# A change to a kernel

A Trainium2 kernel in raw Bass. Each change is traced through the code before it is run; then its result is given, and at the end why.

## The inputs

The reference program's inputs, by name, type and shape:

~~~text
x: float32 [64, 64, 128]
ctx_1024: float32 [64, 64, 128]
mask_Bx1xSxS2_ik1: int32 [64, 1, 64, 64]
L0_xattn_Wq: float32 [128, 1024]
L0_xattn_bq: float32 [1024]
L0_xattn_Wk: float32 [128, 1024]
L0_xattn_bk: float32 [1024]
L0_xattn_Wv: float32 [128, 1024]
L0_xattn_bv: float32 [1024]
L0_xattn_Wu: float32 [1024, 128]
L0_xattn_bu: float32 [128]
L0_ffn_Wq: float32 [16, 8, 128]
L0_ffn_bq: float32 [16, 8]
L0_ffn_Wk: float32 [16, 8, 128]
L0_ffn_bk: float32 [16, 8]
L0_ffn_Wv: float32 [16, 8, 128]
L0_ffn_bv: float32 [16, 8]
L0_ffn_We: float32 [8, 128, 128]
L0_ffn_be: float32 [8, 128]
L0_ffn_Wsw: float32 [8, 128]
L0_ffn_bsw: float32 [8]
L0_ffn_gamma: float32 [128]
L0_ffn_beta: float32 [128]
L1_xattn_Wv: float32 [128, 128]
L1_xattn_bv: float32 [128]
L1_xattn_Wk: float32 [128, 128]
L1_xattn_bk: float32 [128]
L1_xattn_Wq: float32 [128, 128]
L1_xattn_bq: float32 [128]
L1_xattn_Wo: float32 [128, 128]
L1_xattn_bo: float32 [128]
L1_ffn_W_gate: float32 [128, 8]
L1_ffn_W_in: float32 [8, 128, 512]
L1_ffn_b_in: float32 [8, 512]
L1_ffn_W_out: float32 [8, 512, 128]
L1_ffn_b_out: float32 [8, 128]
~~~

## The kernel

This version passes the check below. Parts that the changes do not touch are left out, as marked.

~~~python
from contextlib import ExitStack
import concourse.bass as bass
from concourse import mybir
F32 = mybir.dt.float32
BF16 = mybir.dt.bfloat16
I32 = mybir.dt.int32
U32 = mybir.dt.uint32
ALU = mybir.AluOpType
ACT = mybir.ActivationFunctionType
AX = mybir.AxisListType
P = 128
BATCHES, SEQ, D = 64, 64, 128
TILES = BATCHES * SEQ // P
PER_TILE = P // SEQ
HEADS = 16
CHUNKS = HEADS // 2
PAIRS = CHUNKS // 2
HK = 64
WIDE = HEADS * HK
HD = D // HEADS
EXPERTS = 8
CAPACITY = int(1.2 * BATCHES * SEQ / EXPERTS)
MLP = 512
BLOCKS = MLP // P
# ... lines 25 to 28 left out
VCOL = 2 * HD + 1
DMA = 16
class Tile:
    def __init__(self, pair, odd, count=TILES):
        self.pair, self.odd, self.count = pair, odd, count
        self.index = pair * 2 + odd if odd else pair * 2
    def back(self, lag):
        at = self.odd - lag
        return Tile(self.pair + at // 2 if at // 2 else self.pair, at % 2, self.count)
# ... lines 38 to 40 left out
def wait(eng, sem, value):
    if not isinstance(value, int) or value > 0:
        eng.wait_ge(sem, value)
def apart(eng):
    eng.nop(nofuse=True)
def over_tiles(eng, step, lag, count=TILES):
# ... lines 47 to 65 left out
    def ps(self, name, shape, dt=F32):
        return self.ctx.enter_context(self.nc.psum_tensor(f"{self.tag}_{name}_ps", shape, dt))
    def sem(self, name):
        self.semaphores.append(self.nc.alloc_semaphore(name=f"{self.tag}_{name}"))
        return self.semaphores[-1]
def many(ap, n, axis=2):
    ap = ap.unsqueeze(axis)
    shape = list(ap.shape)
    shape[axis] = n
    return ap.to_broadcast(shape)
# ... lines 76 to 79 left out
        x, ident, eps_pow = keep["x"], keep["ident"], keep["eps_pow"]
# ... lines 81 to 84 left out
        bq = m.sb("bq", [P, CHUNKS])
        bk = m.sb("bk", [P, CHUNKS])
# ... lines 87 to 95 left out
        xc_t = m.sb("xc_t", [P, 2, 2, P])
# ... lines 97 to 105 left out
        out_t = m.sb("out_t", [P, 2, PAIRS, 2, PER_TILE, SEQ])
# ... lines 107 to 110 left out
        up_ps = m.ps("up", [P, 512])
# ... lines 112 to 128 left out
        v_filled = m.sem("v_filled")
# ... lines 130 to 132 left out
        scored = m.sem("scored")
# ... lines 134 to 142 left out
        out_t_done = m.sem("out_t_done")
        up_done = m.sem("up_done")
        x_done = m.sem("x_done")
# ... lines 146 to 187 left out
            def turn_in(t):
                pe.wait_ge(xn_done, t.index + 1)
                pe.wait_ge(ctx_loaded[t.odd], (t.pair + 1) * DMA)
                wait(pe, xc_done, t.index)
                pe.transpose(norm_ps[:, 0:P], xn[:, t.odd, :], ident[:, :])
                pe.transpose(norm_ps[:, P:2 * P], ctx_in[:, t.odd, :], ident[:, :]).then_inc(turned_in, 1)
# ... lines 194 to 212 left out
            def project_v(t, half):
                pe.wait_ge(q_done if half == 0 else k_done, t.index * 2 + 2)
                last = pe.matmul(proj_ps[half][:, :, :], xc_t[:, t.odd, 1, :], wv[:, half * 512:half * 512 + 512],
                                 start=True, stop=True)
                last.then_inc(v_filled, 1)
# ... lines 218 to 226 left out
            def turn_prob(t):
                pe.wait_ge(prob_done, t.index + 1)
                wait(pe, out_t_done, t.index)
                for b in range(PER_TILE):
                    for c in range(PAIRS):
                        h = b * CHUNKS + 2 * c
                        last = pe.transpose(turn_ps[:, b, c * P:(c + 1) * P], prob[:, t.odd, h:h + 2, :], ident[:, :])
                last.then_inc(prob_turned, 1)
# ... lines 235 to 244 left out
            def up(t):
                pe.wait_ge(out_t_done, t.index + 1)
                wait(pe, x_done, t.index)
                for n in range(PAIRS * 2):
                    last = pe.matmul(up_ps[:, 0:D], out_t[:, t.odd, n // 2, n % 2, :, :], wu[:, n // 2, n % 2, :],
                                     start=(n == 0), stop=(n == PAIRS * 2 - 1))
                last.then_inc(up_done, 1)
# ... lines 252 to 278 left out
            def bring_prob(t):
                act.wait_ge(prob_turned, t.index + 1)
                wait(act, mixed, t.index - 1)
                act.copy(prob_t[:, t.odd, :, :, :], turn_ps[:, :, :]).then_inc(prob_t_done, 1)
# ... lines 283 to 302 left out
            def exponent(t):
                act.wait_ge(shifted, t.index + 1)
                act.activation(expo[:, t.odd, :, :], expo[:, t.odd, :, :], ACT.Exp, scale=HK ** -0.5).then_inc(exp_done, 1)
# ... lines 306 to 312 left out
            def bring_in(t):
                act.wait_ge(turned_in, t.index + 1)
                wait(act, v_filled, 2 * t.index - 2)
                act.copy(xc_t[:, t.odd, :, :], norm_ps[:, 0:2 * P]).then_inc(xc_done, 1)
# ... lines 317 to 353 left out
            def normalize(t):
                dve.wait_ge(rstd_done, t.index + 1)
                wait(dve, turned_in, t.index - 1)
                dve.tensor_scalar(xn[:, t.odd, :], x[:, t.index, :], mean_var[:, t.odd, 0:1],
                                  rstd[:, t.odd:t.odd + 1], ALU.subtract, ALU.mult).then_inc(xn_done, 1)
# ... lines 359 to 370 left out
            def shift(t):
                dve.wait_ge(scored, t.index + 1)
                s = score_ps[:, :, :].rearrange("p b (c k) -> p (b c) k", k=SEQ)
                dve.tensor_reduce(top[:, t.odd, :], s, AX.X, ALU.max).then_inc(top_done, 1)
                dve.wait_ge(top_done, t.index + 1)
                wait(dve, prob_done, t.index - 1)
                dve.tensor_tensor(expo[:, t.odd, :, :], s, many(top[:, t.odd, :], SEQ), ALU.subtract).then_inc(shifted, 1)
# ... lines 378 to 382 left out
            def residual(t):
                dve.wait_ge(up_done, t.index + 1)
                dve.wait_ge(x_biased, t.index + 1)
                dve.tensor_tensor(x[:, t.index, :], up_ps[:, 0:D], x[:, t.index, :], ALU.add).then_inc(x_done, 1)
# ... lines 387 to 423 left out
def routed_attention(nc, dram, keep):
    ctx = ExitStack()
    with ctx:
        m = Memory(nc, ctx, "rout")
        x, ident, eps_pow = keep["x"], keep["ident"], keep["eps_pow"]
        w_in = m.sb("w_in", [P, 3 + EXPERTS, D])
        w_t = m.sb("w_t", [P, 3 + EXPERTS, D])
        wsw_in = m.sb("wsw_in", [EXPERTS, D])
        wsw_t = m.sb("wsw_t", [P, EXPERTS])
        bq = m.sb("bq", [P, 1])
        bk = m.sb("bk", [P, 1])
# ... lines 435 to 438 left out
        be = m.sb("be", [P, EXPERTS * D])
        be_parts = m.sb("be_parts", [96, EXPERTS * D], BF16)
        be_ones = m.sb("be_ones", [96, P], BF16)
        head_of = m.sb("head_of", [P, HEADS])
# ... lines 443 to 451 left out
        e_now = m.sb("e_now", [P, 2, D])
        e_all = m.sb("e_all", [P, TILES, D])
        e_t = m.sb("e_t", [P, 2, P])
        qk = m.sb("qk", [P, 2, 2, P])
# ... lines 456 to 464 left out
        hid_t = m.sb("hid_t", [P, 2, P])
# ... lines 466 to 491 left out
        small_ps = m.ps("small", [P, 512])
        qkv_ps = m.ps("qkv", [P, 4, P])
        score_ps = m.ps("score", [P, PER_TILE, CHUNKS * SEQ])
        turn_ps = m.ps("turn", [P, PER_TILE, 512])
        exp_ps = m.ps("exp", [P, EXPERTS, D])
# ... lines 497 to 502 left out
        rstd_done, e_done, e_kept = m.sem("rstd_done"), m.sem("e_done"), m.sem("e_kept")
        e_turned, e_t_done = m.sem("e_turned"), m.sem("e_t_done")
        qk_filled, v_filled = m.sem("qk_filled"), m.sem("v_filled")
        qk_done, v_done = m.sem("qk_done"), m.sem("v_done")
        q_block_done, scored, masked = m.sem("q_block_done"), m.sem("scored"), m.sem("masked")
# ... lines 508 to 510 left out
        hid_turned, hid_t_done, routed = m.sem("hid_turned"), m.sem("hid_t_done"), m.sem("routed")
        experts_done, parts_done = m.sem("experts_done"), m.sem("parts_done")
        logit_done, best_done, place_done = m.sem("logit_done"), m.sem("best_done"), m.sem("place_done")
        less_done, sum_done, chosen_done = m.sem("less_done"), m.sem("sum_done"), m.sem("chosen_done")
        counted, order_done, position_done = m.sem("counted"), m.sem("order_done"), m.sem("position_done")
        kept_done, route_done, gate_done = m.sem("kept_done"), m.sem("route_done"), m.sem("gate_done")
        pick_done, pass_done = m.sem("pick_done"), m.sem("pass_done")
        weight_done, seen_done = m.sem("weight_done"), m.sem("seen_done")
        y_done, z_pre_done, z_done = m.sem("y_done"), m.sem("z_pre_done"), m.sem("z_done")
        z_stats_done, z_mean_done, z_var_done = m.sem("z_stats_done"), m.sem("z_mean_done"), m.sem("z_var_done")
        z_rstd_done, zn_done, zg_done = m.sem("z_rstd_done"), m.sem("zn_done"), m.sem("zg_done")
        xb_done, x_done = m.sem("xb_done"), m.sem("x_done")
# ... lines 523 to 539 left out
        def _(pe):
# ... lines 541 to 560 left out
            def turn_prob(t):
# ... lines 562 to 568 left out
            def mix(t):
                pe.wait_ge(prob_t_done, t.index + 1)
                pe.wait_ge(v_done, t.index + 1)
                for b in range(PER_TILE):
                    for c in range(PAIRS):
                        at = (b * PAIRS + c) * 2 * VCOL
                        last = pe.matmul(turn_ps[:, 0, at:at + 2 * VCOL], prob_t[:, t.odd, b, c, :],
                                         v_block[:, t.odd, b, c, :, :], start=True, stop=True)
# ... lines 577 to 596 stand in the diff
                pe.matmul(small_ps[:, 264:264 + EXPERTS], upto[:, :], chosen_b[:, :], start=True, stop=False)
                pe.matmul(small_ps[:, 264:264 + EXPERTS], ones[:, :], seen[:, :], start=False, stop=True).then_inc(counted, 1)
# ... lines 599 to 604 stand in the diff
                wait(pe, v_done, t.index)
                pe.matmul(qkv_ps[:, 0, :], w_t[:, 0, :], e_t[:, t.odd, :], start=True, stop=True)
                pe.matmul(qkv_ps[:, 1, :], w_t[:, 1, :], e_t[:, t.odd, :], start=True, stop=True).then_inc(qk_filled, 1)
            def project_v(t):
                pe.wait_ge(qk_done, t.index + 1)
# ... lines 610 to 617 stand in the diff
                    turn_prob(three)
# ... lines 619 to 633 stand in the diff
            for n in range(3):
                lo, hi = 4 * n, min(4 * n + 4, 3 + EXPERTS)
                act.wait_ge(w_turned, n + 1)
                act.copy(w_t[:, lo:hi, :], small_ps[:, 0:(hi - lo) * P]).then_inc(w_done, 1)
            act.wait_ge(w_turned, 4)
            act.copy(wsw_t[:, :], small_ps[:, 0:EXPERTS]).then_inc(w_done, 1)
            act.wait_ge(loaded, LOADS * DMA)
# ... lines 641 to 647 stand in the diff
                wait(act, mixed, t.index - 1)
                act.copy(prob_t[:, t.odd, :, :, :], turn_ps[:, :, :]).then_inc(prob_t_done, 1)
            def route_exp(t):
                act.wait_ge(less_done, t.index + 1)
                wait(act, route_done, t.index)
                act.activation(e_logit[:, :], logit[:, :], ACT.Exp, bias=less_best[:, :],
                               accum_out=e_sum[:, :]).then_inc(sum_done, 1)
            def exponent(t):
                act.wait_ge(shifted, t.index + 1)
# ... lines 657 to 663 stand in the diff
                last.then_inc(parts_done, 1)
            def bring_in(t):
# ... lines 666 to 671 stand in the diff
                act.activation(qk[:, t.odd, 0, :], qkv_ps[:, 0, :], ACT.Identity, bias=bq[:, :])
                act.activation(qk[:, t.odd, 1, :], qkv_ps[:, 1, :], ACT.Identity, bias=bk[:, :]).then_inc(qk_done, 1)
            def bring_v(t):
                act.wait_ge(v_filled, t.index + 1)
                wait(act, mixed, t.index - 1)
                for b in range(PER_TILE):
                    for p in range(2):
                        frm = qkv_ps[b * SEQ:(b + 1) * SEQ, 2, :].rearrange("k (c p m) -> k c p m", p=2, m=2 * HD)[:, :, p, :]
# ... lines 680 to 702 stand in the diff
            dve.memset(be_parts[:, :], 0.0).then_inc(be_step, 1)
            dve.memset(be_ones[:, :], 1.0).then_inc(be_step, 1)
# ... lines 705 to 707 left out
            for p in range(2):
                dve.memset(v_block[p * SEQ:(p + 1) * SEQ, :, :, :, p, 2 * HD:VCOL], 1.0).then_inc(be_step, 1)
            for n in range(3):
                row = slice(32 * n, 32 * n + 1)
                dve.tensor_copy(be_parts[row, :], be[row, :]).then_inc(be_step, 1)
# ... lines 713 to 717 left out
            def moments(t):
# ... lines 719 to 727 left out
            def normalize(t):
                dve.wait_ge(rstd_done, t.index + 1)
                wait(dve, e_turned, t.index - 1)
                wait(dve, e_kept, t.index - 1)
                dve.tensor_scalar(e_now[:, t.odd, :], x[:, t.index, :], mean_var[:, t.odd, 0:1],
                                  rstd[:, t.odd:t.odd + 1], ALU.subtract, ALU.mult).then_inc(e_done, 1)
            def mask(t):
# ... lines 735 to 738 left out
                dve.wait_ge(masked, t.index + 1)
                dve.tensor_reduce(top[:, t.odd, :], score[:, t.odd, :, :], AX.X, ALU.max).then_inc(top_done, 1)
            def route(t):
                dve.wait_ge(routed, t.index + 1)
                wait(dve, sum_done, t.index)
                dve.tensor_tensor(logit[:, :], small_ps[:, 256:256 + EXPERTS], bsw[:, :], ALU.add).then_inc(logit_done, 1)
# ... lines 745 to 748 left out
                dve.tensor_scalar(less_best[:, :], best[:, 0:1], -1.0, None, ALU.mult).then_inc(less_done, 1)
# ... lines 750 to 755 stand in the diff
                wait(dve, seen_done, t.index)
                dve.tensor_copy(chosen_b[:, :], chosen[:, :]).then_inc(chosen_done, 1)
            def admit(t):
                dve.wait_ge(counted, t.index + 1)
                dve.tensor_tensor(order[:, :], small_ps[:, 264:264 + EXPERTS], chosen[:, :], ALU.mult).then_inc(order_done, 1)
                dve.tensor_tensor(seen[:, :], seen[:, :], chosen_b[:, :], ALU.add).then_inc(seen_done, 1)
                dve.wait_ge(order_done, t.index + 1)
# ... lines 763 to 774 left out
            def take_hidden(t):
# ... lines 776 to 780 left out
                for b in range(PER_TILE):
                    for h in range(2):
                        rows = slice(h * SEQ, (h + 1) * SEQ)
                        to = hid_raw[b * SEQ:(b + 1) * SEQ, t.odd, :].rearrange("q (n h d) -> q n h d", h=2, d=HD)[:, :, h, :]
                        last = dve.tensor_tensor(to, sums[rows, b, :, h * HD:(h + 1) * HD],
                                                 many(share[rows, t.odd, b, :], HD), ALU.mult)
                last.then_inc(hid_raw_done, 1)
            def finish(t):
                dve.wait_ge(parts_done, t.index + 1)
# ... lines 790 to 792 left out
                dve.scalar_tensor_tensor(z_pre[:, :], hid[:, t.odd, :], pass_on[:, 0:1], y[:, :], ALU.mult,
# ... lines 794 to 799 stand in the diff
                dve.wait_ge(z_stats_done, t.index + 1)
# ... lines 801 to 804 left out
            def finish_scale(t):
                dve.wait_ge(z_rstd_done, t.index + 1)
                wait(dve, zg_done, t.index)
# ... lines 808 to 831 stand in the diff
            pool.memset(causal[:, :], 1.0).then_inc(masks_filled, 1)
# ... lines 833 to 837 left out
            pool.affine_select(out=head_of[:, :], in_=head_of[:, :], compare_op=ALU.is_ge, fill=0.0, base=0,
                               pattern=[[-HD, HEADS]], channel_multiplier=1).then_inc(masks_filled, 1)
# ... lines 840 to 852 left out
            def scale_root(t):
# ... lines 854 to 862 stand in the diff
                pool.tensor_tensor(expo[:, t.odd, :, :], score[:, t.odd, :, :], many(top[:, t.odd, :], SEQ),
                                   ALU.subtract).then_inc(shifted, 1)
            def spread_q(t):
                pool.wait_ge(qk_done, t.index + 1)
                wait(pool, scored, t.index - 1)
                for b in range(PER_TILE):
                    pool.tensor_tensor(q_block[:, t.odd, b, :, :], many(qk[:, t.odd, 0, b * SEQ:(b + 1) * SEQ], HEADS, 1),
                                       many(head_of[:, :], SEQ), ALU.mult).then_inc(q_block_done, 1)
            def bias_hidden(t):
                pool.wait_ge(hid_raw_done, t.index + 1)
# ... lines 873 to 883 stand in the diff
                pool.wait_ge(xb_done, t.index + 1)
# ... lines 885 to 904 stand in the diff
        m = Memory(nc, ctx, "mask")
        x, ident, eps_pow = keep["x"], keep["ident"], keep["eps_pow"]
        w_in = m.sb("w_in", [P, 4, D])
        w_t = m.sb("w_t", [P, 4, D])
        bq = m.sb("bq", [P, 1])
        bk = m.sb("bk", [P, 1])
        bv = m.sb("bv", [P, D])
        bo = m.sb("bo", [P, D])
        head_of = m.sb("head_of", [P, HEADS])
# ... lines 914 to 920 left out
        xc_t = m.sb("xc_t", [P, 2, 2, P])
        qk = m.sb("qk", [P, 2, 2, P])
# ... lines 923 to 929 left out
        out_raw = m.sb("out_raw", [P, 2, D])
# ... lines 931 to 941 stand in the diff
        w_turned, w_done, valid_done = m.sem("w_turned"), m.sem("w_done"), m.sem("valid_done")
        stats_done, mean_done, var_done = m.sem("stats_done"), m.sem("mean_done"), m.sem("var_done")
        rstd_done, xn_done, x_biased = m.sem("rstd_done"), m.sem("xn_done"), m.sem("x_biased")
        turned_in, xc_done = m.sem("turned_in"), m.sem("xc_done")
        qk_filled, v_filled = m.sem("qk_filled"), m.sem("v_filled")
        qk_done, v_done = m.sem("qk_done"), m.sem("v_done")
        q_block_done, scored, masked = m.sem("q_block_done"), m.sem("scored"), m.sem("masked")
        top_done, shifted, exp_done = m.sem("top_done"), m.sem("shifted"), m.sem("exp_done")
        prob_turned, prob_t_done, mixed = m.sem("prob_turned"), m.sem("prob_t_done"), m.sem("mixed")
        share_done, out_raw_done, out_done = m.sem("share_done"), m.sem("out_raw_done"), m.sem("out_done")
        out_turned, out_t_done, up_done, x_done = m.sem("out_turned"), m.sem("out_t_done"), m.sem("up_done"), m.sem("x_done")
# ... lines 953 to 973 left out
        def _(pe):
            pe.wait_ge(loaded, LOADS * DMA)
            for n in range(4):
                last = pe.transpose(norm_ps[:, n * P:n * P + P], w_in[:, n, :], ident[:, :])
            last.then_inc(w_turned, 1)
            pe.wait_ge(w_done, 1)
            pe.wait_ge(zeroed, 3)
            def scores(t):
                pe.wait_ge(q_block_done, 2 * t.index + 2)
                wait(pe, masked, 2 * t.index)
                for b in range(PER_TILE):
                    for c in range(CHUNKS):
                        last = pe.matmul(score_ps[:, b, c * SEQ:(c + 1) * SEQ], q_block[:, t.odd, b, 2 * c:2 * c + 2, :],
                                         qk[:, t.odd, 1, b * SEQ:(b + 1) * SEQ], start=True, stop=True)
                last.then_inc(scored, 1)
            def turn_prob(t):
# ... lines 990 to 996 left out
            def mix(t):
                pe.wait_ge(prob_t_done, t.index + 1)
                pe.wait_ge(v_done, t.index + 1)
                for b in range(PER_TILE):
                    for c in range(PAIRS):
                        at = (b * PAIRS + c) * 2 * VCOL
                        last = pe.matmul(turn_ps[:, 0, at:at + 2 * VCOL], prob_t[:, t.odd, b, c, :],
                                         v_block[:, t.odd, b, c, :, :], start=True, stop=True)
# ... lines 1005 to 1016 stand in the diff
                wait(pe, xc_done, t.index)
                pe.transpose(norm_ps[:, 0:P], xn[:, t.odd, :], ident[:, :])
# ... lines 1019 to 1048 stand in the diff
            act.wait_ge(w_turned, 1)
            act.copy(w_t[:, :, :], norm_ps[:, :]).then_inc(w_done, 1)
            act.wait_ge(loaded, LOADS * DMA)
            act.wait_ge(zeroed, 3)
# ... lines 1053 to 1059 stand in the diff
                act.copy(prob_t[:, t.odd, :, :, :], turn_ps[:, :, :]).then_inc(prob_t_done, 1)
            def exponent(t):
                act.wait_ge(shifted, t.index + 1)
                act.activation(expo[:, t.odd, :, :], expo[:, t.odd, :, :], ACT.Exp, scale=D ** -0.5).then_inc(exp_done, 1)
            def bring_in(t):
                act.wait_ge(turned_in, t.index + 1)
                wait(act, v_filled, t.index - 1)
                act.copy(xc_t[:, t.odd, :, :], norm_ps[:, 0:2 * P]).then_inc(xc_done, 1)
            def bring_qk(t):
# ... lines 1069 to 1098 stand in the diff
            dve.memset(v_block[:, :, :, :, :, :], 0.0).then_inc(zeroed, 1)
            dve.wait_ge(zeroed, 1)
            for p in range(2):
                dve.memset(v_block[p * SEQ:(p + 1) * SEQ, :, :, :, p, 2 * HD:VCOL], 1.0).then_inc(zeroed, 1)
# ... lines 1103 to 1105 left out
            def moments(t):
# ... lines 1107 to 1115 left out
            def normalize(t):
                dve.wait_ge(rstd_done, t.index + 1)
                wait(dve, turned_in, t.index - 1)
                dve.tensor_scalar(xn[:, t.odd, :], x[:, t.index, :], mean_var[:, t.odd, 0:1],
                                  rstd[:, t.odd:t.odd + 1], ALU.subtract, ALU.mult).then_inc(xn_done, 1)
            def mask(t):
# ... lines 1122 to 1131 left out
            def take_out(t):
                dve.wait_ge(mixed, t.index + 1)
                sums = turn_ps[:, 0, 0:PER_TILE * PAIRS * 2 * VCOL].rearrange("p (b n m) -> p b n m", b=PER_TILE, m=VCOL)
                dve.reciprocal(share[:, t.odd, :, :], sums[:, :, :, 2 * HD:VCOL].rearrange("p b n o -> p b (n o)")).then_inc(share_done, 1)
                dve.wait_ge(share_done, t.index + 1)
                wait(dve, out_done, t.index - 1)
                for b in range(PER_TILE):
                    for h in range(2):
                        rows = slice(h * SEQ, (h + 1) * SEQ)
                        to = out_raw[b * SEQ:(b + 1) * SEQ, t.odd, :].rearrange("q (n h d) -> q n h d", h=2, d=HD)[:, :, h, :]
                        last = dve.tensor_tensor(to, sums[rows, b, :, h * HD:(h + 1) * HD],
                                                 many(share[rows, t.odd, b, :], HD), ALU.mult)
                last.then_inc(out_raw_done, 1)
# ... lines 1145 to 1151 stand in the diff
                dve.tensor_tensor(q_block[:, t.odd, 1, :, :], many(qk[:, t.odd, 0, SEQ:P], HEADS, 1),
                                  many(head_of[:, :], SEQ), ALU.mult).then_inc(q_block_done, 1)
            def find_valid(t):
                wait(dve, masked, 2 * t.index - 2)
# ... lines 1156 to 1176 stand in the diff
            pool.wait_ge(masks_filled, 1)
            pool.affine_select(out=head_of[:, :], in_=head_of[:, :], compare_op=ALU.is_ge, fill=0.0, base=0,
                               pattern=[[-HD, HEADS]], channel_multiplier=1).then_inc(masks_filled, 1)
            pool.wait_ge(masks_filled, 2)
            pool.affine_select(out=head_of[:, :], in_=head_of[:, :], compare_op=ALU.is_ge, fill=0.0, base=HD - 1,
                               pattern=[[HD, HEADS]], channel_multiplier=-1).then_inc(masks_done, 1)
            pool.wait_ge(masks_done, 1)
            pool.wait_ge(loaded, LOADS * DMA)
            def shift(t):
                pool.wait_ge(top_done, t.index + 1)
                wait(pool, prob_turned, t.index - 1)
                pool.tensor_tensor(expo[:, t.odd, :, :], score[:, t.odd, :, :], many(top[:, t.odd, :], SEQ),
                                   ALU.subtract).then_inc(shifted, 1)
            def spread_q(t):
                pool.wait_ge(qk_done, t.index + 1)
                wait(pool, scored, t.index - 1)
                pool.tensor_tensor(q_block[:, t.odd, 0, :, :], many(qk[:, t.odd, 0, 0:SEQ], HEADS, 1),
                                   many(head_of[:, :], SEQ), ALU.mult).then_inc(q_block_done, 1)
            def scale_root(t):
                pool.wait_ge(var_done, t.index + 1)
                pool.tensor_tensor(rstd[:, t.odd:t.odd + 1], var_eps[:, t.odd:t.odd + 1], eps_pow[:, :],
                                   ALU.pow).then_inc(rstd_done, 1)
            def bias_x(t):
                pool.wait_ge(xn_done, t.index + 1)
                pool.tensor_tensor(x[:, t.index, :], x[:, t.index, :], bo[:, :], ALU.add).then_inc(x_biased, 1)
            def bias_out(t):
                pool.wait_ge(out_raw_done, t.index + 1)
# ... lines 1204 to 1221 stand in the diff
        rows = EXPERTS * BLOCKS + EXPERTS
        bias = m.sb("bias", [rows, P])
        rest = m.sb("rest", [rows, 2, P])
        part = m.sb("part", [rows, 3, P], BF16)
# ... lines 1226 to 1228 left out
        def _(sp):
            sp.dma_start(bias[0:EXPERTS * BLOCKS, :], dram["L1_ffn_b_in"].rearrange("x (c m) -> (x c) m", m=P)).then_inc(loaded, DMA)
            sp.dma_start(bias[EXPERTS * BLOCKS:rows, :], dram["L1_ffn_b_out"]).then_inc(loaded, DMA)
# ... lines 1232 to 1254 left out
def select_experts(nc, dram, keep):
    ctx = ExitStack()
    with ctx:
        m = Memory(nc, ctx, "sel")
        x, ident, eps_pow = keep["x"], keep["ident"], keep["eps_pow"]
# ... lines 1260 to 1277 left out
        which = m.sb("which", [P, 2, 8], U32)
# ... lines 1279 to 1297 left out
        index = m.sb("index", [P, SORTED])
# ... lines 1299 to 1317 left out
        order_done, seen_done, spread_done = m.sem("order_done"), m.sem("seen_done"), m.sem("spread_done")
# ... lines 1319 to 1356 left out
        def _(act):
            def step(t):
# ... lines 1359 to 1363 left out
                if two.live:
                    act.wait_ge(less_done, two.index + 1)
                    wait(act, share_done, two.index - 1)
                    act.activation(second[:, two.odd, :], best[:, two.odd, 1:2], ACT.Exp,
                                   bias=less_best[:, two.odd, :]).then_inc(second_done, 1)
# ... lines 1369 to 1389 left out
            def normalize(t):
                dve.wait_ge(rstd_done, t.index + 1)
                wait(dve, turned, t.index - 1)
                wait(dve, xn_copied, t.index - 1)
                dve.tensor_scalar(xn[:, t.odd, :], x[:, t.index, :], mean_var[:, t.odd, 0:1],
                                  rstd[:, t.odd:t.odd + 1], ALU.subtract, ALU.mult).then_inc(xn_done, 1)
# ... lines 1396 to 1536 left out
        ident, w_in, w_out, b_parts, table = (keep[n] for n in ("ident", "w_in", "w_out", "b_parts", "table"))
# ... lines 1538 to 1541 left out
        hid_t = m.sb("hid_t", [P, 2, BLOCKS, P])
# ... lines 1543 to 1551 left out
        hid_turned, hid_t_done, y_summed, y_done = m.sem("hid_turned"), m.sem("hid_t_done"), m.sem("y_summed"), m.sem("y_done")
# ... lines 1553 to 1636 left out
def combine(nc, dram, keep, out):
    ctx = ExitStack()
    with ctx:
# ... lines 1640 to 1644 left out
        first_done, x_done, written = m.sem("first_done"), m.sem("x_done"), m.sem("written")
        out_tiles = out.rearrange("b s d -> (b s) d").rearrange("(t p) d -> p t d", p=P)
        WRITES = 8
# ... lines 1648 to 1681 left out
    x, ident, eps_pow = keep["x"], keep["ident"], keep["eps_pow"]
# ... lines 1683 to 1708 left out
            "mask": m.sb("mask", [P, TILES, PER_TILE * SEQ], I32), "x_loaded": m.sem("x_loaded"),
# ... lines 1710 to 1746 left out
~~~

## The check

Each version is built for the chip and then run in the instruction-level simulator with its race detector on. The run must end, and the outputs must be finite and agree with the reference within bounds. A version can fail by a data race, a semaphore race, a deadlock, NaN or inf, wrong values, a read of memory that it has not written, or a refusal by the build. The simulator fills memory that was never written with NaN and refuses most reads of bytes that still belong to an earlier tile. The race detector takes semaphore waits and drains, with what follows from them, as order. Queue order serves between TensorE's matmuls and transposes, except in the row-tile case below; on another engine it does not order a compute instruction's write after an earlier compute instruction's read, whatever the distance. It also counts as data races, when nothing orders them, two engines on one PSUM bank and 32-partition quadrant, reads included; two matmuls from different row tiles of one tiling mode into one bank and quadrant; and two Pool instructions in which different Q7 cores both read or both write the same 16 partitions, the cores being counted from each operand's start partition. A wait on an engine's compute instruction covers its earlier compute instructions. Most reads of SBUF or PSUM bytes last written under another tensor's name are refused, padding included.

## Change 1, to the kernel above

~~~diff
--- before.py
+++ after.py
@@ -577,20 +577,23 @@
                 last.then_inc(mixed, 1)
             def turn_hidden(t):
                 pe.wait_ge(hid_done, t.index + 1)
+                wait(pe, order_done, t.index)
                 at = t.index + 4
                 pe.wait_ge(e_t_done, min(at, TILES) if isinstance(at, int) else at)
                 pe.transpose(small_ps[:, P:2 * P], hid[:, t.odd, :], ident[:, :]).then_inc(hid_turned, 1)
-            def experts(t):
-                pe.wait_ge(hid_t_done, t.index + 1)
-                wait(pe, parts_done, t.index)
-                pe.matmul(small_ps[:, 256:256 + EXPERTS], hid_t[:, t.odd, :], wsw_t[:, :], start=True,
-                          stop=True).then_inc(routed, 1)
-                for n in range(2):
-                    part = slice(n * 4, n * 4 + 4)
-                    pe.matmul(exp_ps[:, part, :], hid_t[:, t.odd, :], w_t[:, 3 + n * 4:7 + n * 4, :], start=True, stop=False)
-                    last = pe.matmul(exp_ps[:, part, :], be_ones[:, :], be_parts[:, n * 512:n * 512 + 512],
-                                     start=False, stop=True)
-                last.then_inc(experts_done, 1)
+            def experts(t, half):
+                part = slice(half * 4, half * 4 + 4)
+                if half == 0:
+                    pe.wait_ge(hid_t_done, t.index + 1)
+                    at = t.index + 5
+                    pe.wait_ge(e_t_done, min(at, TILES) if isinstance(at, int) else at)
+                    pe.matmul(small_ps[:, 256:256 + EXPERTS], hid_t[:, t.odd, :], wsw_t[:, :], start=True,
+                              stop=True).then_inc(routed, 1)
+                    wait(pe, parts_done, t.index)
+                pe.matmul(exp_ps[:, part, :], hid_t[:, t.odd, :], w_t[:, 3 + half * 4:7 + half * 4, :], start=True,
+                          stop=False)
+                pe.matmul(exp_ps[:, part, :], be_ones[:, :], be_parts[:, half * 512:half * 512 + 512],
+                          start=False, stop=True).then_inc(experts_done, 1)
             def count(t):
                 pe.wait_ge(chosen_done, t.index + 1)
                 wait(pe, seen_done, t.index)
@@ -599,6 +602,7 @@
             def turn_in(t):
                 pe.wait_ge(e_done, t.index + 1)
                 wait(pe, e_t_done, t.index)
+                wait(pe, order_done, t.index - 4)
                 pe.transpose(small_ps[:, 0:P], e_now[:, t.odd, :], ident[:, :]).then_inc(e_turned, 1)
             def project_qk(t):
                 pe.wait_ge(e_t_done, t.index + 1)
@@ -610,8 +614,12 @@
                 pe.matmul(qkv_ps[:, 2, :], e_t[:, t.odd, :], w_t[:, 2, :], start=True, stop=True).then_inc(v_filled, 1)
             def step(t):
                 now, one, two, three, four = t, t.back(1), t.back(2), t.back(3), t.back(4)
+                if one.live:
+                    project_qk(one)
                 if two.live:
                     scores(two)
+                if now.live:
+                    turn_in(now)
                 if four.live:
                     turn_hidden(four)
                 if three.live:
@@ -619,15 +627,12 @@
                 if one.live:
                     project_v(one)
                 if four.live:
-                    experts(four)
+                    experts(four, 0)
                 if three.live:
                     mix(three)
                 if four.live:
+                    experts(four, 1)
                     count(four)
-                    pe.wait_ge(order_done, four.index + 1)
-                if now.live:
-                    turn_in(now)
-                    project_qk(now)
             over_tiles(pe, step, 4)
         @block.scalar
         def _(act):
@@ -641,7 +646,7 @@
             act.wait_ge(be_step, 11)
             def bring_hidden(t):
                 act.wait_ge(hid_turned, t.index + 1)
-                wait(act, experts_done, t.index - 1)
+                wait(act, experts_done, 2 * t.index - 2)
                 act.copy(hid_t[:, t.odd, :], small_ps[:, P:2 * P]).then_inc(hid_t_done, 1)
             def bring_prob(t):
                 act.wait_ge(prob_turned, t.index + 1)
@@ -657,7 +662,7 @@
                 act.activation(expo[:, t.odd, :, :], expo[:, t.odd, :, :], ACT.Exp, scale=D ** -0.5).then_inc(exp_done, 1)
             def weigh(t):
                 act.wait_ge(weight_done, t.index + 1)
-                act.wait_ge(experts_done, t.index + 1)
+                act.wait_ge(experts_done, 2 * t.index + 2)
                 wait(act, y_done, t.index)
                 for n in range(EXPERTS):
                     last = act.activation(parts[:, n, :], exp_ps[:, n, :], ACT.Copy, scale=weight[:, n:n + 1])
@@ -666,6 +671,7 @@
                 act.wait_ge(e_turned, t.index + 1)
                 wait(act, v_filled, t.index - 1)
                 act.copy(e_t[:, t.odd, :], small_ps[:, 0:P]).then_inc(e_t_done, 1)
+                act.copy(e_all[:, t.index, :], e_now[:, t.odd, :]).then_inc(e_kept, 1)
             def bring_qk(t):
                 act.wait_ge(qk_filled, t.index + 1)
                 wait(act, scored, t.index - 1)
@@ -680,23 +686,24 @@
                         last = act.copy(v_block[p * SEQ:(p + 1) * SEQ, t.odd, b, :, p, 0:2 * HD], frm)
                 last.then_inc(v_done, 1)
             def step(t):
-                now, one, two, three, four = t, t.back(1), t.back(2), t.back(3), t.back(4)
+                now, one, three, four, five = t, t.back(1), t.back(3), t.back(4), t.back(5)
+                if one.live:
+                    bring_qk(one)
+                if three.live:
+                    exponent(three)
+                if five.live:
+                    weigh(five)
                 if four.live:
                     bring_hidden(four)
+                if now.live:
+                    bring_in(now)
                 if three.live:
                     bring_prob(three)
                 if four.live:
                     route_exp(four)
-                if two.live:
-                    exponent(two)
-                if four.live:
-                    weigh(four)
                 if one.live:
                     bring_v(one)
-                if now.live:
-                    bring_in(now)
-                    bring_qk(now)
-            over_tiles(act, step, 4)
+            over_tiles(act, step, 5)
         @block.vector
         def _(dve):
             dve.wait_ge(loaded, LOADS * DMA)
@@ -750,6 +757,7 @@
                 apart(dve)
                 dve.max_index(place[:, :], best[:, :], logit[:, :]).then_inc(place_done, 1)
                 dve.wait_ge(place_done, t.index + 1)
+                wait(dve, weight_done, t.index)
                 dve.tensor_tensor(chosen[:, :], number[:, :], place[:, 0:1].to_broadcast([P, EXPERTS]),
                                   ALU.is_equal).then_inc(pick_done, 1)
                 dve.wait_ge(pick_done, t.index + 1)
@@ -794,6 +802,7 @@
                                          ALU.add).then_inc(z_pre_done, 1)
                 dve.wait_ge(z_pre_done, t.index + 1)
                 dve.wait_ge(e_kept, t.index + 1)
+                wait(dve, zn_done, t.index)
                 dve.tensor_tensor(z[:, :], z_pre[:, :], e_all[:, t.index, :], ALU.add).then_inc(z_done, 1)
                 dve.wait_ge(z_done, t.index + 1)
                 dve.bn_stats(z_stats[:, :], z[:, :]).then_inc(z_stats_done, 1)
@@ -808,24 +817,24 @@
                 dve.tensor_scalar(zn[:, :], z[:, :], z_mean_var[:, 0:1], z_rstd[:, 0:1], ALU.subtract,
                                   ALU.mult).then_inc(zn_done, 1)
             def step(t):
-                now, one, two, three, four = t, t.back(1), t.back(2), t.back(3), t.back(4)
+                now, two, four, five, six = t, t.back(2), t.back(4), t.back(5), t.back(6)
+                if now.live:
+                    moments(now)
+                if four.live:
+                    take_hidden(four)
+                if six.live:
+                    finish_scale(six)
+                if five.live:
+                    admit(five)
+                if now.live:
+                    normalize(now)
                 if two.live:
                     mask(two)
                 if four.live:
                     route(four)
-                if now.live:
-                    moments(now)
-                if four.live:
-                    admit(four)
-                if now.live:
-                    normalize(now)
-                if four.live:
-                    finish(four)
-                if three.live:
-                    take_hidden(three)
-                if four.live:
-                    finish_scale(four)
-            over_tiles(dve, step, 4)
+                if five.live:
+                    finish(five)
+            over_tiles(dve, step, 6)
         @block.gpsimd
         def _(pool):
             pool.memset(head_of[:, :], 1.0).then_inc(masks_filled, 1)
@@ -854,9 +863,6 @@
                 pool.wait_ge(var_done, t.index + 1)
                 pool.tensor_tensor(rstd[:, t.odd:t.odd + 1], var_eps[:, t.odd:t.odd + 1], eps_pow[:, :],
                                    ALU.pow).then_inc(rstd_done, 1)
-            def keep_e(t):
-                pool.wait_ge(e_done, t.index + 1)
-                pool.tensor_copy(e_all[:, t.index, :], e_now[:, t.odd, :]).then_inc(e_kept, 1)
             def shift(t):
                 pool.wait_ge(top_done, t.index + 1)
                 wait(pool, prob_turned, t.index - 1)
@@ -873,11 +879,13 @@
                 wait(pool, z_pre_done, t.index - 1)
                 wait(pool, hid_turned, t.index - 1)
                 pool.tensor_tensor(hid[:, t.odd, :], hid_raw[:, t.odd, :], bv[:, :], ALU.add).then_inc(hid_done, 1)
-            def finish(t):
+            def bias_x(t):
                 wait(pool, x_done, t.index)
                 pool.tensor_tensor(xb[:, :], x[:, t.index, :], beta[:, :], ALU.add).then_inc(xb_done, 1)
+            def scale_z_root(t):
                 pool.wait_ge(z_var_done, t.index + 1)
                 pool.tensor_tensor(z_rstd[:, :], z_var_eps[:, :], eps_pow[:, :], ALU.pow).then_inc(z_rstd_done, 1)
+            def finish(t):
                 pool.wait_ge(zn_done, t.index + 1)
                 pool.tensor_tensor(zg[:, :], zn[:, :], gamma[:, :], ALU.mult).then_inc(zg_done, 1)
                 pool.wait_ge(zg_done, t.index + 1)
@@ -885,20 +893,22 @@
                 apart(pool)
                 pool.tensor_tensor(x[:, t.index, :], xb[:, :], zg[:, :], ALU.add).then_inc(x_done, 1)
             def step(t):
-                now, one, two, three, four = t, t.back(1), t.back(2), t.back(3), t.back(4)
+                now, one, two, four, five, six = t, t.back(1), t.back(2), t.back(4), t.back(5), t.back(6)
+                if now.live:
+                    scale_root(now)
+                if four.live:
+                    bias_hidden(four)
+                if six.live:
+                    finish(six)
+                if one.live:
+                    spread_q(one)
+                if five.live:
+                    bias_x(five)
                 if two.live:
                     shift(two)
-                if now.live:
-                    scale_root(now)
-                if one.live:
-                    spread_q(one)
-                if now.live:
-                    keep_e(now)
-                if four.live:
-                    finish(four)
-                if three.live:
-                    bias_hidden(three)
-            over_tiles(pool, step, 4)
+                if five.live:
+                    scale_z_root(five)
+            over_tiles(pool, step, 6)
 def masked_attention(nc, dram, keep):
     ctx = ExitStack()
     with ctx:
@@ -931,11 +941,11 @@
         out = m.sb("out", [P, 2, D])
         out_t = m.sb("out_t", [P, 2, P])
         norm_ps = m.ps("norm", [P, 512])
-        qkv_ps = m.ps("qkv", [P, 4, P])
+        qk_ps = m.ps("qk", [P, 4, P])
         score_ps = m.ps("score", [P, PER_TILE, CHUNKS * SEQ])
         turn_ps = m.ps("turn", [P, PER_TILE, 512])
-        turn_out_ps = m.ps("turn_out", [P, 512])
-        up_ps = m.ps("up", [P, 512])
+        v_ps = m.ps("v", [P, 512])
+        up_ps = m.ps("up", [P, 2, 256])
         loaded, zeroed = m.sem("loaded"), m.sem("zeroed")
         masks_filled, masks_done = m.sem("masks_filled"), m.sem("masks_done")
         ctx_loaded = [m.sem(f"ctx_loaded{i}") for i in range(2)]
@@ -1005,12 +1015,11 @@
                 last.then_inc(mixed, 1)
             def turn_out(t):
                 pe.wait_ge(out_done, t.index + 1)
-                wait(pe, out_t_done, t.index)
-                pe.transpose(turn_out_ps[:, 0:P], out[:, t.odd, :], ident[:, :]).then_inc(out_turned, 1)
+                wait(pe, x_done, t.index)
+                pe.transpose(up_ps[:, 0, 0:P], out[:, t.odd, :], ident[:, :]).then_inc(out_turned, 1)
             def up(t):
                 pe.wait_ge(out_t_done, t.index + 1)
-                wait(pe, x_done, t.index)
-                pe.matmul(up_ps[:, 0:D], out_t[:, t.odd, :], w_t[:, 3, :], start=True, stop=True).then_inc(up_done, 1)
+                pe.matmul(up_ps[:, 1, 0:D], out_t[:, t.odd, :], w_t[:, 3, :], start=True, stop=True).then_inc(up_done, 1)
             def turn_in(t):
                 pe.wait_ge(xn_done, t.index + 1)
                 pe.wait_ge(ctx_loaded[t.odd], (t.pair + 1) * DMA)
@@ -1019,30 +1028,30 @@
                 pe.transpose(norm_ps[:, P:2 * P], ctx_in[:, t.odd, :], ident[:, :]).then_inc(turned_in, 1)
             def project_qk(t):
                 pe.wait_ge(xc_done, t.index + 1)
+                wait(pe, qk_done, t.index)
+                pe.matmul(qk_ps[:, 0, :], w_t[:, 0, :], xc_t[:, t.odd, 0, :], start=True, stop=True)
+                pe.matmul(qk_ps[:, 1, :], w_t[:, 1, :], xc_t[:, t.odd, 1, :], start=True, stop=True).then_inc(qk_filled, 1)
+            def project_v(t):
                 wait(pe, v_done, t.index)
-                pe.matmul(qkv_ps[:, 0, :], w_t[:, 0, :], xc_t[:, t.odd, 0, :], start=True, stop=True)
-                pe.matmul(qkv_ps[:, 1, :], w_t[:, 1, :], xc_t[:, t.odd, 1, :], start=True, stop=True).then_inc(qk_filled, 1)
-            def project_v(t):
-                pe.wait_ge(qk_done, t.index + 1)
-                pe.matmul(qkv_ps[:, 2, :], xc_t[:, t.odd, 1, :], w_t[:, 2, :], start=True, stop=True).then_inc(v_filled, 1)
+                pe.matmul(v_ps[:, 0:D], xc_t[:, t.odd, 1, :], w_t[:, 2, :], start=True, stop=True).then_inc(v_filled, 1)
             def step(t):
                 now, one, two, three, four = t, t.back(1), t.back(2), t.back(3), t.back(4)
+                if one.live:
+                    project_qk(one)
                 if two.live:
                     scores(two)
+                if three.live:
+                    turn_prob(three)
+                if one.live:
+                    project_v(one)
                 if four.live:
                     turn_out(four)
-                if three.live:
-                    turn_prob(three)
-                if four.live:
-                    up(four)
-                if one.live:
-                    project_v(one)
                 if now.live:
                     turn_in(now)
                 if three.live:
                     mix(three)
-                if now.live:
-                    project_qk(now)
+                if four.live:
+                    up(four)
             over_tiles(pe, step, 4)
         @block.scalar
         def _(act):
@@ -1053,7 +1062,7 @@
             def bring_out(t):
                 act.wait_ge(out_turned, t.index + 1)
                 wait(act, up_done, t.index - 1)
-                act.copy(out_t[:, t.odd, :], turn_out_ps[:, 0:P]).then_inc(out_t_done, 1)
+                act.copy(out_t[:, t.odd, :], up_ps[:, 0, 0:P]).then_inc(out_t_done, 1)
             def bring_prob(t):
                 act.wait_ge(prob_turned, t.index + 1)
                 wait(act, mixed, t.index - 1)
@@ -1069,30 +1078,29 @@
                 act.wait_ge(qk_filled, t.index + 1)
                 wait(act, scored, t.index - 1)
                 wait(act, q_block_done, 2 * t.index - 2)
-                act.activation(qk[:, t.odd, 0, :], qkv_ps[:, 0, :], ACT.Identity, bias=bq[:, :])
-                act.activation(qk[:, t.odd, 1, :], qkv_ps[:, 1, :], ACT.Identity, bias=bk[:, :]).then_inc(qk_done, 1)
+                act.activation(qk[:, t.odd, 0, :], qk_ps[:, 0, :], ACT.Identity, bias=bq[:, :])
+                act.activation(qk[:, t.odd, 1, :], qk_ps[:, 1, :], ACT.Identity, bias=bk[:, :]).then_inc(qk_done, 1)
             def bring_v(t):
                 act.wait_ge(v_filled, t.index + 1)
                 wait(act, mixed, t.index - 1)
                 for b in range(PER_TILE):
                     for p in range(2):
-                        frm = qkv_ps[b * SEQ:(b + 1) * SEQ, 2, :].rearrange("k (c p m) -> k c p m", p=2, m=2 * HD)[:, :, p, :]
+                        frm = v_ps[b * SEQ:(b + 1) * SEQ, 0:D].rearrange("k (c p m) -> k c p m", p=2, m=2 * HD)[:, :, p, :]
                         last = act.copy(v_block[p * SEQ:(p + 1) * SEQ, t.odd, b, :, p, 0:2 * HD], frm)
                 last.then_inc(v_done, 1)
             def step(t):
-                now, one, two, three, four = t, t.back(1), t.back(2), t.back(3), t.back(4)
+                now, one, three, four = t, t.back(1), t.back(3), t.back(4)
+                if one.live:
+                    bring_qk(one)
+                if three.live:
+                    exponent(three)
+                    bring_prob(three)
                 if four.live:
                     bring_out(four)
-                if three.live:
-                    bring_prob(three)
                 if now.live:
                     bring_in(now)
-                if two.live:
-                    exponent(two)
                 if one.live:
                     bring_v(one)
-                if now.live:
-                    bring_qk(now)
             over_tiles(act, step, 4)
         @block.vector
         def _(dve):
@@ -1145,7 +1153,7 @@
             def residual(t):
                 dve.wait_ge(up_done, t.index + 1)
                 dve.wait_ge(x_biased, t.index + 1)
-                dve.tensor_tensor(x[:, t.index, :], up_ps[:, 0:D], x[:, t.index, :], ALU.add).then_inc(x_done, 1)
+                dve.tensor_tensor(x[:, t.index, :], up_ps[:, 1, 0:D], x[:, t.index, :], ALU.add).then_inc(x_done, 1)
             def spread_q(t):
                 dve.wait_ge(qk_done, t.index + 1)
                 wait(dve, scored, t.index - 1)
@@ -1156,21 +1164,21 @@
                 dve.tensor_scalar(valid[:, t.odd, :, :].rearrange("p b k -> p (b k)"),
                                   keep["mask"][:, t.index, :], 0, None, ALU.not_equal).then_inc(valid_done, 1)
             def step(t):
-                now, one, two, three, four = t, t.back(1), t.back(2), t.back(3), t.back(4)
-                if two.live:
-                    mask(two)
+                now, one, two, four, five = t, t.back(1), t.back(2), t.back(4), t.back(5)
+                if four.live:
+                    take_out(four)
                 if now.live:
                     moments(now)
-                    find_valid(now)
-                if one.live:
+                if one.live:
+                    find_valid(one)
                     spread_q(one)
                 if now.live:
                     normalize(now)
-                if four.live:
-                    residual(four)
-                if three.live:
-                    take_out(three)
-            over_tiles(dve, step, 4)
+                if five.live:
+                    residual(five)
+                if two.live:
+                    mask(two)
+            over_tiles(dve, step, 5)
         @block.gpsimd
         def _(pool):
             pool.memset(head_of[:, :], 1.0).then_inc(masks_filled, 1)
@@ -1204,18 +1212,18 @@
                 wait(pool, out_turned, t.index - 1)
                 pool.tensor_tensor(out[:, t.odd, :], out_raw[:, t.odd, :], bv[:, :], ALU.add).then_inc(out_done, 1)
             def step(t):
-                now, one, two, three = t, t.back(1), t.back(2), t.back(3)
-                if two.live:
-                    shift(two)
+                now, one, two, four = t, t.back(1), t.back(2), t.back(4)
                 if now.live:
                     scale_root(now)
+                if four.live:
+                    bias_out(four)
                 if one.live:
                     spread_q(one)
                 if now.live:
                     bias_x(now)
-                if three.live:
-                    bias_out(three)
-            over_tiles(pool, step, 3)
+                if two.live:
+                    shift(two)
+            over_tiles(pool, step, 4)
 def load_mlp(nc, dram, keep):
     with ExitStack() as ctx:
         m = Memory(nc, ctx, "load")
~~~

### Trace

1. The diff in order, routed_attention first.
   - PE: `turn_hidden` gains `wait(pe, order_done, t.index)`. `experts` splits into halves, each incrementing `experts_done`. `turn_in` gains `order_done >= t.index - 4`. The step is reordered, and `project_qk` moves to `one`.
   - ACT: `experts_done` thresholds double. `bring_in` also copies `e_now` to `e_all`. `exponent` moves to lag 3 and `weigh` to lag 5.
   - DVE: `chosen` waits on `weight_done`, `z` waits on `zn_done`, and lags reach 6.
   - Pool: `keep_e` is removed, `finish` is split in three, and lags reach 6.
   - masked_attention: `qkv_ps` becomes `qk_ps` plus `v_ps`. `turn_out_ps` merges into `up_ps` [P, 2, 256]. Lags move.

2. PSUM space. In masked_attention, norm, qk, v and up take 2 KiB each, score takes 2×512 fp32 (CHUNKS*SEQ = 512, 4 KiB) and turn takes 4 KiB. That is 4 + 2 + 2 = 8 banks, as before. `up_ps` is 512 fp32, one bank.

3. Bank of `up_ps`. PE `turn_out(t)` waits `x_done >= t`, so the residual of t-1 has read. ACT `bring_out(t)` reads after `out_turned`. PE `up(t)` waits `out_t_done >= t+1`, so the ACT read is over. DVE `residual(t)` reads after `up_done`. The next PE write waits for `x_done`. Each bank user is chained to the previous one.

4. Does that chain deadlock? PE step s has `turn_out(s-4)` needing `x_done >= s-4`, hence residual(s-5), which DVE runs in step s after `take_out(s-4)`, `moments(s)`, `find_valid(s-1)`, `spread_q(s-1)` and `normalize(s)`.
   - `take_out(s-4)` needs `mix(s-4)`, PE step s-1. `out_done` is from an earlier tile.
   - `spread_q(s-1)` needs `qk_done` of s-1: ACT `bring_qk(s-1)` first in step s, after PE `project_qk(s-1)` first in step s. `scored` at s-2 counts means scores(s-3), PE step s-1.
   - `normalize(s)` needs the root from Pool, first in its step s, after `moments(s)`.
   - residual(s-5) needs `up(s-5)`, PE step s-1.
   None needs PE beyond `project_qk(s-1)`, which stands before `turn_out`.

5. The rest of masked PE step s. `scores(s-2)` needs `q_block_done` 2(s-2)+2, from step s-1 of DVE and Pool, and `masked >= 2(s-2)`: mask(s-3), DVE step s-1 last. `mask(s-3)` may need exp or shift results, on left-out lines, but those tiles are older. `turn_prob(s-3)` follows a probability for s-3; ACT `exponent(s-3)` runs in step s after `bring_qk(s-1)`, fed by Pool `shift(s-3)`, last in step s-1. The bodies of `mask` and `turn_prob` are left out; which engine makes `prob` in masked_attention is not printed, `prob` perhaps being `expo`. `turn_in(s)` needs `xn_done` s+1 from DVE `normalize(s)`, which stands before the residual. `mix(s-3)` needs `bring_prob(s-3)` and `bring_v(s-1)`-or-older. ACT order is `bring_qk`, `exponent`, `bring_prob`, `bring_out`, `bring_in`, `bring_v`, and PE order is qk, scores, `turn_prob`, v, `turn_out`, `turn_in`, mix, up. The two orders agree. `up(s-4)` needs `bring_out(s-4)`, earlier than ACT's wait for `turn_in`. No cycle appears.

6. `project_v` lost its `qk_done` wait: is `xc_t` present? `project_qk(t)` waited `xc_done` earlier on the same PE. `v_ps` is its own bank, and `v_done >= t` covers its readers. `bring_in(t)` overwrites `xc_t[t.odd]` after `v_filled >= t-1`, which covers tile t-2's q and k reads on the same PE. `project_qk` waits `qk_done >= t`, closing the `qk_ps` bank.

7. masked data slots with longer lags. `mask` two and Pool `shift` two keep their lag; `shift(t)` waits `prob_turned >= t-1` before rewriting `expo`. `find_valid` moves to one with `masked >= 2t-2`. Pool `bias_x(t)` adds to x after `xn_done`. `out_raw` is guarded by `out_done`. DVE `take_out(t)` writes `share[t.odd]`, read only by DVE; its earlier reads are t-2, with `out_done >= t-1` behind older waits: step s `take_out(t)` follows a residual of t-2 in program order, whose `up_done` derives from `out_raw_done` of t-2. The `turn_ps` reads of take_out(t) must end before `turn_prob(t+1)`; that wait is unprinted but existed at the old lag. With PE step s+1 `turn_prob(t+1=s-2)` and DVE `take_out(s-3)` first in step s+1, this can be met.

8. routed `small_ps` bank: columns 0:128 turn_in, 128:256 hidden, 256:264 logits, 264:272 count; readers are ACT and DVE. PE order in step s: qk(s-1), scores(s-2), `turn_in(s)`, `turn_hidden(s-4)`, turn_prob, v, experts0(s-4), mix, experts1, `count(s-4)`.
   - `turn_in(s)` must follow DVE's `order` read of count(s-5): `order_done >= s-4` means admit(s-5). Closed.
   - `turn_hidden(s-4)` waits `e_t_done >= s+1`, so ACT's read of `turn_in(s)` is over.
   - The routing matmul waits `hid_t_done >= s-3`, the ACT read, and `e_t_done >= t+5 = s+1`.
   - `count(s-4)` writes after `chosen_done`, which follows `logit_done`'s read on DVE. The DVE read is waited on by `chosen_done`, whose chain covers earlier DVE instructions. Closed.
   In the tail, s = 32: `turn_in` is gone, thresholds cap at 32, and `order_done >= t.index` still guards `turn_hidden`.

9. Does the routed order deadlock? ACT step s: `bring_qk(s-1)`, `exponent(s-3)`, `weigh(s-5)`, `bring_hidden(s-4)`, `bring_in(s)`, bring_prob, route_exp, bring_v. PE's `turn_hidden(s-4)` waits `e_t_done >= s+1`, that is `bring_in(s)`, which ACT issues only after `bring_hidden(s-4)`. `bring_hidden(s-4)` itself waits `hid_turned >= s-3`, which `turn_hidden(s-4)` increments. Question: is the threshold really s+1? With t = s-4, `at = t.index + 4 = s`, so the wait is `e_t_done >= s`, meaning `bring_in(s-1)`. There is no cycle; step 8's bullet on `turn_hidden` was wrong.

10. Correction followed through. In step s, PE issues `turn_in(s)`, incrementing `e_turned`, then `turn_hidden(s-4)`, waiting for `e_t_done >= s`. ACT may, after `hid_turned`, run `bring_hidden(s-4)` then `bring_in(s)`. Between the `turn_in` write and `turn_hidden` write both are PE. ACT cannot reach `bring_in(s)` until `bring_hidden(s-4)` has passed `hid_turned >= s-3`, so its read of 0:128 follows PE's `turn_hidden` write. The next PE write, the routing matmul, waits `e_t_done >= s+1`. The bank is closed by ACT order.

11. `e_t_done` now increments before the `e_all` copy; does anyone need the copy? `normalize(t)` waits `e_kept >= t-1` and `finish` waits `e_kept >= t+1`. ACT's read of `e_now` needs `e_done`, implied by `e_turned` through PE's wait.

12. `experts_done`: 2t+2 for weigh, 2t-2 for `bring_hidden`. `exp_ps` spans two banks; experts(t,0) waits `parts_done >= t`, i.e. weigh(t-1) in ACT step s, ahead of `bring_hidden`. weigh(s-5) needs `weight_done` from admit(s-5), DVE step s, after `take_hidden(s-4)` and `finish_scale(s-6)`; those need mix(s-4), PE step s-1, and Pool `scale_z_root(s-6)`, Pool step s-1 last. Pool step s begins with scale_root, `bias_hidden(s-4)`, then `finish(s-6)`, after `zn_done`. DVE agrees. admit(s-5) needs count(s-5), PE step s-1, which needs route(s-5), DVE step s-1. `turn_in(s)` needs `normalize(s)`, after admit. route(s-4) needs `routed` and `sum_done`, supplied by experts0 and `route_exp`. No cycle.

13. Buffers at the new lags. `finish(t)` rewrites `z_pre`, `z`; `z` now waits `zn_done >= t`. `z_rstd`: `scale_z_root(t)` waits `z_var_done >= t+1`, after finish_scale(t-1) on DVE. `xb`: `bias_x(s-5)` follows Pool `finish(s-6)` and waits `x_done >= s-5`, which that finish meets. `hid`: `bias_hidden(t)` waits `z_pre_done >= t-1`. `share`/`sums` follow as before. `chosen` waits `weight_done >= t`, before its rewrite while admit's readers finished. `hid_raw` guard is unprinted. `y`, `pass_on` are written in admit or finish, after DVE waits.

14. Weighing. The riskiest new access is the shared `small_ps` bank, closed by `order_done`, `e_t_done` and ACT order; the merged `up_ps` bank closes by `x_done` and `out_t_done`. The unprinted bodies of `mask`, `take_hidden` and `over_tiles` leave residual risk, chiefly of a race on a lag. The forecast is that the version passes.

Verdict before the run: it passes the check (chance of passing: 70 in 100).

### Result

The version failed with a semaphore race.

~~~text
SemaphoreRace: DVE (I-4652) increments semaphore 126:mask_q_block_done from 2 to 3 and is not ordered after PE (I-3952)'s wait for it >= 2, which can be met by Pool (I-5054) (incremented it to 2) and also by this update: on hardware the wait may pass after either.
~~~

## Trying a fix

Pool and DVE each add one to `q_block_done` per tile. The message's PE wait for 2 is `scores` of tile 0, and DVE's update from 2 to 3 is its half of tile 1. DVE's two halves alone could meet that wait while Pool's half of tile 0 is unfinished. Before the change, `mask(two)` stood before DVE's `spread_q(one)` and waited for `scored` of the previous tile. The change moved it to the end. What remains is `wait(dve, scored, t.index - 1)`, which for tile 1 waits for nothing and later covers only tile t-2. Each spread needs `scored >= t.index`, which follows PE's wait for tile t-1. Pool's `shift(two)` moved the same way, so its spread has the same weak threshold and is mended too. Step 4 checked this wait only for deadlock.

~~~diff
--- before.py
+++ after.py
@@ -1157,5 +1157,5 @@
             def spread_q(t):
                 dve.wait_ge(qk_done, t.index + 1)
-                wait(dve, scored, t.index - 1)
+                wait(dve, scored, t.index)
                 dve.tensor_tensor(q_block[:, t.odd, 1, :, :], many(qk[:, t.odd, 0, SEQ:P], HEADS, 1),
                                   many(head_of[:, :], SEQ), ALU.mult).then_inc(q_block_done, 1)
@@ -1198,5 +1198,5 @@
             def spread_q(t):
                 pool.wait_ge(qk_done, t.index + 1)
-                wait(pool, scored, t.index - 1)
+                wait(pool, scored, t.index)
                 pool.tensor_tensor(q_block[:, t.odd, 0, :, :], many(qk[:, t.odd, 0, 0:SEQ], HEADS, 1),
                                    many(head_of[:, :], SEQ), ALU.mult).then_inc(q_block_done, 1)
~~~

Both halves of tile t now follow PE's wait for tile t-1, which also orders them after the increments that ACT's wait for `2 * t.index - 2` counts. The new wait should not deadlock: in step t+1 PE issues `scores(t-1)` right after `project_qk(t)`, and it needs only spreads and masks of step t. No count or buffer changes. The remaining risk is a second fault in the reordered steps, hidden by this one or resting on left-out waits. Chance of passing: 82 in 100.

The patched version passed the check.

The pass confirms that the message is gone and that the new waits do not deadlock; the version was not run on a chip. It cures the race but adds more order than needed: neither half of `q_block` for tile t can be filled while `scores` of tile t-1 runs, although `q_block` has two slots. "Each spread needs" is too strong. Pool's hunk was not tested alone, and its increment likely already followed both earlier ones through `var_done`. That `mask` waits for `scored` was a guess at left-out lines.

## Why change 1 failed

An increment that a wait did not count is safe if it is ordered after that wait, or after the increments that the wait counted. The message states the first half, and the second follows from how a count is met. Where an increment that it does not count lacks such order, a sum over two engines cannot tell whose increments arrived. `qk_done` gave no such order, since PE issues `project_qk(one)` before `scores(two)`. Earlier, `mask(two)` ahead of DVE's `spread_q(one)` likely supplied it; the body of `mask` is not printed. On a chip (not run) PE could read Pool's half of `q_block` before it is written, so harm is possible.

The trace in hindsight. Step 5 passed over the fault. It said `scores(s-2)` needs `q_block_done` 2(s-2)+2 "from step s-1 of DVE and Pool" and tested only that the count would be reached, assuming that those increments alone could reach it.

Step 4 already held the contrary fact: besides `qk_done`, `spread_q(s-1)` waits only for scores(s-3), so it may run before `scores(s-2)`. Step 7 recorded that `mask` and `shift` "keep their lag" but did not ask what their new place in the step removed. The patched version puts the missing order into the spreads themselves, so it no longer rests on where `mask` stands.

Step 8's second bullet misread `at = t.index + 4` as s+1; step 9 corrected it to s. Step 12 handled `experts_done`, which has one incrementing engine and so lacks this fault. Step 14 ranked PSUM banks as riskiest and named no shared semaphore.

To carry over. When a reordering moves a waiting call past an increment, list every engine that increments each counted semaphore. If two do, check whether a later increment of one engine can meet a wait in place of the other's. An increment that the wait does not count and that could meet it in place of a counted one must be ordered after the wait, or after the increments that the wait counts.
